# A change to a kernel

A Trainium2 kernel in raw Bass. Each change is traced through the code before it is run; then its result is given, and at the end why.

## The inputs

From the reference program:

~~~python
kernel_name = 'mk_flamingo_gated_d1_seqx_r4_f5d648'
~~~

The reference program's inputs, by name, type and shape:

~~~text
x: float32 [4, 512, 256]
ctx_2048: float32 [4, 512, 512]
g_xattn: float32 [1]
g_ffn: float32 [1]
L0_xattn_w_qkv: float32 [768, 256]
L0_xattn_w_proj: float32 [256, 256]
L0_xattn_b_proj: float32 [256]
L0_ffn_router_w: float32 [256, 8]
L0_ffn_w1: float32 [8, 256, 1024]
L0_ffn_w2: float32 [8, 1024, 256]
L0_ffn_bias: float32 [1, 1, 256]
~~~

## The kernel

This version passes the check below. Parts that the changes do not touch are left out, as marked.

~~~python
from contextlib import ExitStack
import concourse.bass as bass
from concourse import mybir
ALU = mybir.AluOpType
ACT = mybir.ActivationFunctionType
F32 = mybir.dt.float32
F32R = mybir.dt.float32r
BF16 = mybir.dt.bfloat16
U32 = mybir.dt.uint32
I32 = mybir.dt.int32
AX_X = mybir.AxisListType.X
P = 128
B, T, C = 4, 512, 256
H, D = 16, 16
TC = 512
NKEY = TC + T
KT = NKEY // P
QT = T // P
G, HG = 4, 4
NGROUP = B * G
E, F, TOPK = 8, 1024, 2
EW = 32
NTOK = B * T
CAP = NTOK // E
SLOTS = TOPK * CAP
NSLOT = E * SLOTS
ROW = C + TOPK + 1
NPART = 3
PAIRS = [(0, 0), (0, 1), (0, 2), (1, 0), (1, 1), (2, 0)]
KROWS = len(PAIRS) * D
AROWS = KROWS + NPART
EPS = 1e-5
ROOT_SEED = 1597463007.0
NEWTON = 3
NORM_LINKS = 7 + 3 * NEWTON
NOBODY = 1 << 20
DROPPED = 1 << 16
SLOTS_PER_GROUP = 16
STEPS = NGROUP * SLOTS_PER_GROUP
PERIOD = G * SLOTS_PER_GROUP
LEAD = 24
TURN = PERIOD - LEAD
UNITS_AFTER = {B - 2: (2, 2, 2, 2, 2), B - 1: (2, 2, 2, 4, 4)}
NP = 4
# ... lines 45 to 69 left out
ROUTE_AT = {7: ["attn_t0"], 8: ["attn_t1"], 10: ["proj0"], 11: ["stats0"], 12: ["proj1"],
# ... lines 71 to 74 left out
LAST_EARLY = {STEPS - 23: "last_t0", STEPS - 19: "last_proj0", STEPS + 2: "last_proj_2", STEPS + 6: "last_proj_3"}
LAST_ROUTE_AT = {7: ["last_t1"], 8: ["last_proj1", "variance"] + ["newton"] * NEWTON + ["norm0", "norm1"],
                 9: ["last_x1_t"], 10: ["router", "router_t", "softmax", "top2", "expert_of", "ranks", "scatter"]}
SHARED = ("last_t0", "last_t1", "turn_out", "turn_max", "attn_t0", "attn_t1", "proj0", "proj1", "x1_t0", "x1_t1", "router", "router_t",
          "ranks")
TURNS = 2 * G + 9
class Tally:
    def __init__(self):
        self.n, self.reg, self.per = 0, None, 0
    def step(self, m=1):
        self.n += m
    def at(self, d=0):
        return self.n + d if self.reg is None else self.reg * self.per + (self.n + d)
    def begin(self, reg, per):
        self.reg, self.per, self.n0 = reg, per, self.n
    def end(self, turns):
        assert self.n - self.n0 == self.per, (self.n - self.n0, self.per)
        self.n, self.reg = self.n0 + self.per * turns, None
def build(nc, x_in, ctx_kT, ctx_v, g_x, g_f, w_qkvT, w_projT, b_proj, router_w, w1, w2, bias, out):
    stack = ExitStack()
    phase1 = ExitStack()
    phase2 = ExitStack()
    def sb(name, shape, dt, where=stack):
        return where.enter_context(nc.sbuf_tensor(name, shape, dt))
    def sem(name):
        return stack.enter_context(nc.semaphore(name))
    with stack:
# ... lines 102 to 108 left out
        tanh_g = sb("tanh_g", [P, 2], F32)
        b_row = sb("b_row", [P, C], F32)
        bias_row = sb("bias_row", [P, C], F32)
        x_sb = sb("x_sb", [P, B * QT, C], F32)
# ... lines 113 to 115 left out
        meanvar = sb("meanvar", [P, B * QT, 2], F32)
        rstd = sb("rstd", [P, B * QT], F32)
        var = sb("var", [P, B * QT], F32)
        held_p = sb("held_p", [P, 10], F32)
        held = sb("held", [P, 2], F32)
# ... lines 121 to 127 left out
        o_natT = sb("o_natT", [P, 2, T], F32, phase1)
        w_p = sb("w_p", [P, 2, C], F32, phase1)
        w_r = sb("w_r", [P, 2, EW], F32, phase1)
        lgT = sb("logits_T", [P, P], F32, phase1)
        xd = sb("xd", [P, QT, ROW], F32, phase1)
        x1T = sb("x1T", [P, 2, T], F32, phase1)
        rden = sb("rden", [P, QT, HG], F32, phase1)
        mx = sb("mx", [P, 2, SLOTS_PER_GROUP], F32, phase1)
        neg_m = sb("neg_m", [SLOTS_PER_GROUP, P], F32, phase1)
        neg_parts = sb("neg_parts", [SLOTS_PER_GROUP, NPART, P], BF16, phase1)
        lmax = sb("lmax", [P, QT], F32, phase1)
        lshift = sb("lshift", [P, QT, E], F32, phase1)
        lexp = sb("lexp", [P, QT, E], F32, phase1)
# ... lines 141 to 146 left out
        hot_sum = sb("hot_sum", [P, TOPK * E], F32, phase1)
        carry = sb("carry", [P, TOPK * E], BF16, phase1)
        pos = sb("pos", [P, QT, TOPK * E], F32, phase1)
        over = sb("over", [P, QT, TOPK * E], F32, phase1)
        slot_f = sb("slot_f", [P, QT, TOPK], F32, phase1)
        slot_u = sb("slot_u", [P, QT, TOPK], U32, phase1)
        parts = sb("parts", [P, NPART, 4, T], BF16, phase1)
        c_parts = sb("c_parts", [P, NPART, 2, T], BF16, phase1)
        empty = sb("empty", [P, ROW], F32, phase1)
        with ExitStack() as early:
            xn = sb("xn", [P, QT, C], F32, early)
            xnT = sb("xnT", [P, 2, T], F32, early)
            w_qkv = sb("w_qkv", [P, 2, 3 * C], F32, early)
            qk = sb("qk", [P, 4, T], F32, early)
            ctxk = sb("ctxk", [P, 2, T], F32, early)
        pexp = [sb(f"pexp{i}", [P, HG, T], F32, phase1) for i in range(NP)]
        phase1.close()
        w1_p = [[sb(f"w1_{h}0", [P, 2, F], F32R, phase2) for h in ("hi", "lo")]]
        w2_p = [[sb(f"w2_{h}0", [P, F // P, C], F32R, phase2) for h in ("hi", "lo")]]
        w1_raw.append(sb("w1_raw1", [P, 2, F], F32, phase2))
        w2_raw.append(sb("w2_raw1", [P, F // P, C], F32, phase2))
# ... lines 168 to 176 left out
        ps = stack.enter_context(nc.psum_tensor("ps", [P, 8, 512], F32))
        q_dram = nc.dram_tensor("q_parts", (B, NPART, C, T), BF16, kind="Internal").ap()
        k_dram = nc.dram_tensor("k_parts", (B, NPART, C, NKEY), BF16, kind="Internal").ap()
        slot_dram = nc.dram_tensor("slot_rows", (NSLOT, ROW), F32, kind="Internal").ap()
        chain_v, chain_p = sem("chain_v"), sem("chain_p")
# ... lines 182 to 189 left out
        parts_done, cparts_done = [sem("q_parts_done"), sem("k_parts_done")], sem("cparts_done")
        parts_out, cparts_out = [sem("q_parts_stored"), sem("k_parts_stored")], sem("cparts_stored")
        xb_done = sem("xb_done")
# ... lines 193 to 196 left out
        st_ready, exp_done = sem("scores_ready"), sem("exp_done")
        pv_done, o_copied = sem("pv_done"), sem("o_copied")
        v_set = sem("v_set")
        misc_ready, misc_free = sem("misc_ready"), sem("misc_free")
        shift_done = sem("shift_parts_done")
        x1_done, xd_done = sem("x1_done"), sem("xd_done")
        last_ready, x1T_done = sem("last_ready"), sem("x1T_done")
        lexp_done, hot_done, slot_done = sem("lexp_done"), sem("hot_done"), sem("slot_done")
        res_done, res_out, scattered = sem("residual_done"), sem("residual_stored"), sem("scattered")
        w_raw_in = [sem(f"w_raw_in{i}") for i in range(2)]
        xe_in = [sem(f"xe_in{i}") for i in range(2)]
        xeT_ready, xeT_done = sem("xeT_ready"), sem("xeT_done")
        w_hi, w1_lo, w2_lo = sem("w_hi"), sem("w1_lo"), sem("w2_lo")
# ... lines 210 to 212 left out
        xd_free = sem("xd_free")
        def bank(i, n=1):
            return ps[:, i, :] if n == 1 else ps[:, i:i + n, :]
        def pieces(x):
            flat = x[:, :, :].rearrange("p a b -> p (a b)")
            return [flat[:, 0:F], flat[:, F:2 * F]]
        def scores_bank(c, j):
            return bank(j if c > STEPS - LEAD and c % 2 else 4 + j)
        MISC = bank(7)
        SPE = SLOTS // P
        FT = F // P
        def run_steps(eng, steps, tallies, turn=TURN):
            steps(0, turn)
            with eng.Fori(0, B - 1) as i:
                for t, per in tallies:
                    t.begin(i, per)
                steps(turn, turn + PERIOD, i)
                for t, per in tallies:
                    t.end(B - 1)
            steps(turn + PERIOD * (B - 1), STEPS + PERIOD)
# ... lines 233 to 236 left out
            def load_ctxk(b):
                sp.wait_ge(cparts_done, b + 1)
                sp.dma_start(ctxk[:, :, :], ctx_kT[b].rearrange("(m p) t -> p m t", p=P)).then_inc(ctxk_in, 16)
            def store_ctx(b):
                sp.wait_ge(cparts_done, b + 2)
                for i in range(NPART):
                    sp.dma_start(k_dram[b, i, :, 0:TC].rearrange("(m p) t -> p m t", p=P),
                                 c_parts[:, i, :, :]).then_inc(cparts_out, 16)
                if b + 1 < B:
                    load_ctxk(b + 1)
            def store_qk(b):
                for half, dram in enumerate((q_dram[b], k_dram[b, :, :, TC:NKEY])):
                    sp.wait_ge(parts_done[half], b + 2)
                    for i in range(NPART):
                        sp.dma_start(dram[i].rearrange("(m p) t -> p m t", p=P),
                                     parts[:, i, 2 * half:2 * half + 2, :]).then_inc(parts_out[half], 16)
            def wait_stored(b):
                sp.wait_ge(cparts_out, 3 * 16 * (b + 2))
                for half in range(2):
                    sp.wait_ge(parts_out[half], 3 * 16 * (b + 2))
            def fill_slots(piece):
                n = NSLOT // P // 4
                sp.wait_ge(empty_done, 1)
                sp.dma_start(slot_dram.rearrange("(n p) c -> p n c", p=P)[:, piece * n:(piece + 1) * n, :],
                             empty[:, :].rearrange("p (o c) -> p o c", o=1).to_broadcast([P, n, ROW])) \
                    .then_inc(empty_out, 16)
            def shift_rows(g):
                sp.wait_ge(shift_done, shifts.at())
                for i in range(NPART):
                    sp.dma_start(q6[KROWS + i:KROWS + i + 1, HG * g:HG * (g + 1), :]
                                 .rearrange("o h (q t) -> o (h q) t", t=P),
                                 neg_parts[:, i, :]).then_inc(shift_in[g], 16)
            def load_weights(e, k):
                sp.dma_start(w1_raw[k][:, :, :], w1[bass.ds(e, 1)].rearrange("a (k p) f -> p (a k) f", p=P)) \
                    .then_inc(w_raw_in[k], 16)
                sp.dma_start(w2_raw[k][:, :, :], w2[bass.ds(e, 1)].rearrange("a (k p) c -> p (a k) c", p=P)) \
                    .then_inc(w_raw_in[k], 16)
            def load_rows(e, k):
                sp.dma_start(xe[k][:, :, :], slot_dram[bass.ds(e * SLOTS, SLOTS), :]
                             .rearrange("(s p) c -> p s c", p=P)).then_inc(xe_in[k], 16)
            def load_group(b, g):
                for r, (pq, pk) in enumerate(PAIRS):
                    sp.dma_start(q6[r * D:(r + 1) * D, HG * g:HG * (g + 1), :],
                                 q_dram[bass.ds(b, 1), pq, HG * D * g:HG * D * (g + 1), :]
                                 .rearrange("a (h d) t -> d (a h) t", d=D)).then_inc(qk_in[g], 16)
                    sp.dma_start(k6[r * D:(r + 1) * D, HG * g:HG * (g + 1), :],
                                 k_dram[bass.ds(b, 1), pk, HG * D * g:HG * D * (g + 1), :]
                                 .rearrange("a (h d) t -> d (a h) t", d=D)).then_inc(qk_in[g], 16)
# ... lines 285 to 323 left out
            def steps(c0, c1, i=0):
                for c in range(c0, c1):
                    for what, n in steps_at(c):
                        if what == "scores":
                            st.step(2)
                        elif what == "load":
                            sp.wait_ge(st_ready, st.at(-4))
                            load_group(i + n // G, n % G)
                        elif what == "turn_max":
                            shifts.step()
                            shift_rows(n % G)
# ... lines 335 to 341 left out
            def reload(n, k):
                sp.wait_ge(w1_lo, n * 2 + 2)
                sp.wait_ge(w2_lo, n * 2 + 2)
                load_weights(n + 2, k)
                sp.wait_ge(y_done, (n + 1) * SPE + 2)
                load_rows(n + 2, k)
# ... lines 348 to 352 left out
        def _(pool):
            link_n = Tally()
            def link(ins):
                ins.then_inc(chain_p, 1)
                link_n.step()
                pool.wait_ge(chain_p, link_n.at())
            def touch(k):
                return pool.tensor_tensor(held_p[:, k:k + 1], held_p[:, 9:10], held_p[:, 9:10], ALU.mult)
            def hold(k):
                touch(k).then_inc(chain_p, 1)
                link_n.step()
            def copy(dst, src):
                names = {2: "p (a) -> p a", 3: "p (a b) -> p a b", 4: "p (a b c) -> p a b c"}[len(src.shape)]
                units = {k: 1 for k in "abc"[:len(src.shape) - 2]}
                one = held_p[0:src.shape[0], 9:10].rearrange(names, **units)
                return pool.tensor_tensor(dst, src, one.to_broadcast(list(src.shape)), ALU.mult)
            def spread(row, n):
                return row[:, :].rearrange("p (o c) -> p o c", o=1).to_broadcast([P, n, C])
# ... lines 371 to 391 left out
            def batch(b):
                pool.wait_ge(ctxk_in, (b + 1) * 16)
                pool.wait_ge(cparts_out, (b + 1) * (3 * 16))
                link(copy(c_parts[:, 0], ctxk[:, :, :]))
                link(pool.tensor_tensor(ctxk[:, :, :], ctxk[:, :, :], c_parts[:, 0], ALU.subtract))
                link(copy(c_parts[:, 1], ctxk[:, :, :]))
                pool.tensor_tensor(c_parts[:, 2], ctxk[:, :, :], c_parts[:, 1], ALU.subtract) \
                    .then_inc(cparts_done, 1)
            pv, turn, rt = Tally(), Tally(), Tally()
            def set_v(b, g):
                for half in range(2):
                    ins = copy(
                        v_ones[:, half * QT:(half + 1) * QT, HG * g:HG * (g + 1), 0:D],
                        v_stash[:, half, bass.ds(b, 1), :, HG * D * g:HG * D * (g + 1)]
                        .rearrange("p o t (h d) -> p (o t) h d", d=D))
                ins.then_inc(v_set, 1)
            def cut_max():
                pool.wait_ge(misc_free, turn.at())
                link(copy(neg_parts[:, 0, :], neg_m[:, :]))
                link(pool.tensor_tensor(neg_m[:, :], neg_m[:, :], neg_parts[:, 0, :], ALU.subtract))
                link(copy(neg_parts[:, 1, :], neg_m[:, :]))
                pool.tensor_tensor(neg_parts[:, 2, :], neg_m[:, :], neg_parts[:, 1, :], ALU.subtract) \
                    .then_inc(shift_done, 1)
            def last_part(b):
                pool.wait_ge(middle_done, b + 1)
                pool.tensor_tensor(parts[:, 2, 0:2, :], qk[:, 0:2, :], parts[:, 1, 0:2, :], ALU.subtract) \
                    .then_inc(parts_done[0], 1)
# ... lines 419 to 437 left out
            pool.wait_ge(xn_done, B)
            pool.tensor_tensor(x_sb[:, :, :], x_sb[:, :, :], spread(b_row, B * QT), ALU.add).then_inc(xb_done, 1)
            def cut_w1(n, k):
                for j, (lo, raw, hi) in enumerate(zip(pieces(w1_p[k][1]), pieces(w1_raw[k]), pieces(w1_p[k][0]))):
                    pool.wait_ge(w_hi, n * 4 + (j + 1))
                    pool.tensor_tensor(lo, raw, hi, ALU.subtract).then_inc(w1_lo, 1)
            def steps(c0, c1, i=0):
                for c in range(c0, c1):
                    for what, n in steps_at(c):
                        if what in SHARED:
                            turn.step()
                        if what == "norm1" and c >= STEPS:
                            cut_w1(0, 0)
                        if what == "values":
                            pv.step()
                        elif what == "set_v":
                            pool.wait_ge(pv_done, pv.at(-1 - 2 * KT))
                            set_v(i + n // G, n % G)
                        elif what == "turn_max":
                            pool.wait_ge(shift_in[(n - 1) % G], (i + ((n - 1) // G + 1)) * (16 * NPART))
                            cut_max()
                        elif what == "scatter":
                            rt.step()
                            pool.wait_ge(empty_out, 4 * 16)
                            pool.wait_ge(slot_done, rt.at())
                            hold(0)
                            for t in range(QT):
                                for k in range(TOPK):
                                    pool.indirect_dma_start(
                                        out=slot_dram, out_offset=bass.IndirectOffsetOnAxis(
                                            ap=slot_u[:, t, k:k + 1], axis=0),
                                        in_=xd[:, t, :], in_offset=None,
                                        bounds_check=NSLOT - 1, oob_is_err=False).then_inc(scattered, 16)
                            pool.wait_ge(xd_done, rt.at())
                            rows = x_sb[:, bass.ds(i * QT + n * QT, QT), :]
                            pool.tensor_tensor(rows, rows, spread(bias_row, QT), ALU.add).then_inc(res_done, 1)
                            pool.wait_ge(res_done, rt.at())
                            hold(1)
                            pool.dma_start(out[bass.ds(i * T + n * T, T), :].rearrange("(q p) c -> p q c", p=P),
                                           rows).then_inc(res_out, 16)
                            pool.wait_ge(scattered, rt.at() * (QT * TOPK * 16))
                            touch(2).then_inc(xd_free, 1)
            run_steps(pool, steps, [(pv, G * KT), (turn, TURNS), (rt, 1), (link_n, 3 * G + 2)])
            def add_rows(n, k):
                pool.wait_ge(tok_done, n + 1)
                link(touch(8))
                for s in range(SPE):
                    pool.wait_ge(y_done, n * SPE + (s + 3))
                    hold(3 + s)
                    pool.indirect_dma_start(
                        out=out, out_offset=bass.IndirectOffsetOnAxis(ap=tok_u[k][:, s:s + 1], axis=0),
                        in_=y_sb[k][:, s, :], in_offset=None, bounds_check=NTOK - 1, oob_is_err=False,
                        compute_op=ALU.add).then_inc(added, 16)
                pool.wait_ge(added, n * (SPE * 16) + SPE * 16)
                touch(7).then_inc(rows_added, 1)
# ... lines 493 to 503 left out
        @block.scalar
        def _(act):
            act.sem_inc(qkv_out, 6)
            act.sem_inc(h_out, 4)
            act.wait_ge(gate_in, 32)
            act.activation(tanh_g[:, :], gates[:, :], ACT.Tanh).then_inc(gates_done, 1)
            st, kt_n, turn, oc, rt, tmax = (Tally() for _ in range(6))
            def evict(dst, scale=1.0, src=MISC):
                turn.step()
                act.wait_ge(misc_ready, turn.at())
                return act.activation(dst, src, ACT.Copy, scale=scale).then_inc(misc_free, 1)
            def cut_high(n, k):
                act.wait_ge(w_raw_in[k], (n - k) * 16 + 32)
                for raw, part in ((w1_raw, w1_p), (w2_raw, w2_p)):
                    for hi, src in zip(pieces(part[k][0]), pieces(raw[k])):
                        act.activation(hi, src, ACT.Copy).then_inc(w_hi, 1)
            def turn_max():
                tmax.step()
                evict(neg_m[:, :], -1.0, MISC[0:SLOTS_PER_GROUP, 0:P])
            def project(b, last=False):
                for k in range(2):
                    act.wait_ge(xnT_ready, b * 2 + (k + 1))
                    act.activation(xnT[:, k, :], bank(6 + k), ACT.Copy).then_inc(xnT_done, 1)
                for j in range(2):
                    act.wait_ge(qkv_ready, b * 6 + (j + 1))
                    act.activation(v_stash[:, 1, bass.ds(b, 1), 2 * j:2 * j + 2, :].rearrange("p o t c -> p (o t c)"),
                                   bank(6 + j), ACT.Copy).then_inc(qkv_out, 1)
                for m in range(4):
                    if m % 2 == 0:
# ... lines 533 to 536 left out
                    act.activation(qk[:, m, :], bank(4 + m % 2), ACT.Copy, scale=scale)
                    act.activation(parts[:, 0, m, :], bank(4 + m % 2), ACT.Copy, scale=scale).then_inc(qkv_out, 1)
                    if m == 2:
                        act.wait_ge(high_done, b + 1)
                        act.activation(parts[:, 1, 0:2, :], qk[:, 0:2, :], ACT.Copy).then_inc(middle_done, 1)
                        if last:
                            turn_max()
# ... lines 544 to 546 left out
            def steps(c0, c1, i=0):
                for c in range(c0, c1):
                    for what, n in steps_at(c):
                        if what == "scores":
                            kt, pair = c % SLOTS_PER_GROUP // 2, c % 2
                            buf = pexp[kt % NP]
                            if pair == 0:
                                kt_n.step()
                                if c >= 2 * NP:
                                    act.wait_ge(pv_done, kt_n.at(-NP))
                            for j in range(2):
                                st.step()
                                act.wait_ge(st_ready, st.at())
                                act.activation(buf[:, 2 * pair + j, :], scores_bank(c, j), ACT.Exp).then_inc(exp_done, 1)
                        elif what == "copy_out":
                            oc.step()
                            act.wait_ge(pv_done, oc.at() * KT)
                            act.wait_ge(misc_ready, turn.at())
                            act.activation(o_t[:, :], bank(6), ACT.Copy).then_inc(o_copied, 1)
                        elif what == "turn_max":
                            act.wait_ge(shift_done, tmax.at())
                            turn_max()
                        elif what in ("attn_t0", "attn_t1"):
                            evict(o_natT[:, int(what[-1]), :])
                        elif what in ("last_t0", "last_t1"):
                            evict(o_natT[:, int(what[-1]), :])
                        elif what in ("x1_t0", "x1_t1"):
                            evict(x1T[:, int(what[-1]), :])
                        elif what == "router":
                            evict(lgT[:, :], src=MISC[:, 0:P])
                        elif what == "last_x1_t":
                            act.wait_ge(last_ready, 3)
                            act.activation(x1T[:, 0, :], bank(4), ACT.Copy).then_inc(x1T_done, 1)
                        elif what in SHARED:
                            turn.step()
                        elif what == "softmax":
                            rt.step()
                            act.wait_ge(misc_free, turn.at())
                            act.activation(lexp[:, :, :], lshift[:, :, :], ACT.Exp).then_inc(lexp_done, 1)
                        if what == "last_t1":
                            cut_high(0, 0)
            for half in range(2):
                act.wait_ge(parts_done[half], B + 1)
            act.wait_ge(cparts_done, B + 1)
            run_steps(act, steps, [(st, 2 * PERIOD), (kt_n, G * KT), (turn, TURNS), (oc, G), (rt, 1), (tmax, G)])
            def hidden(n):
                for f in range(FT):
                    act.wait_ge(h_ready, n * FT + (f + 1))
                    act.wait_ge(hid_done, n * FT + (f + 1))
                    act.activation(hid[:, f % 4, :], bank(2 + f % 4), ACT.Gelu_apprx_tanh).then_inc(h_out, 1)
                    act.wait_ge(h_out, n * FT + (f + 5))
                    act.activation(hid_p[0][:, f, :], hid[:, f % 4, :], ACT.Copy).then_inc(hhi_done, 1)
            hidden(0)
            with act.Fori(0, (E - 2) // 2) as j:
# ... lines 601 to 607 left out
        def _(dve):
            link_n = Tally()
            def link(ins):
                ins.then_inc(chain_v, 1)
                link_n.step()
                dve.wait_ge(chain_v, link_n.at())
            def hold():
                dve.tensor_copy(held[:, 0:1], held[:, 1:2]).then_inc(chain_v, 1)
                link_n.step()
            def x_row(b, t):
                return x_sb[:, bass.ds(b * QT + t, 1), :].rearrange("p o c -> p (o c)")
            def moments(slots, row):
                for t in slots:
                    ins = dve.bn_stats(stats[:, t, :], row(t))
                return ins
            def variance(slots):
                hold()
                for t in slots:
                    ins = dve.bn_aggr(meanvar[:, t, :], stats[:, t, :])
                link(ins)
                at = slice(slots[0], slots[-1] + 1)
                link(dve.tensor_scalar(var[:, at], meanvar[:, at, 1], EPS, None, ALU.add))
                link(dve.tensor_scalar(rstd[:, at].bitcast(I32), var[:, at].bitcast(I32), -0.5, ROOT_SEED,
                                       ALU.mult, ALU.add))
            def newton(slots):
                at = slice(slots[0], slots[-1] + 1)
                link(dve.scalar_tensor_tensor(out=root_t[:, at], in0=rstd[:, at], scalar=-0.5, in1=rstd[:, at],
                                              op0=ALU.mult, op1=ALU.mult))
                link(dve.tensor_tensor(root_t[:, at], root_t[:, at], var[:, at], ALU.mult))
                link(dve.scalar_tensor_tensor(out=rstd[:, at], in0=root_t[:, at], scalar=1.5, in1=rstd[:, at],
                                              op0=ALU.add, op1=ALU.mult))
            def normalise(dst, b, tiles, slot=0):
                for t in tiles:
                    ins = dve.tensor_scalar(dst[:, t, 0:C], x_row(b, t), meanvar[:, slot + t, 0:1],
                                            rstd[:, slot + t:slot + t + 1], ALU.subtract, ALU.mult)
                return ins
            def norms_of(slots):
                link(moments(slots, lambda t: x_sb[:, t, :]))
                variance(slots)
                for _ in range(NEWTON):
                    newton(slots)
            def cut_q(b):
                dve.wait_ge(qkv_out, b * 6 + 10)
                dve.tensor_tensor(qk[:, 0:2, :], qk[:, 0:2, :], parts[:, 0, 0:2, :], ALU.subtract) \
                    .then_inc(high_done, 1)
            def cut_k(b):
                dve.wait_ge(qkv_out, b * 6 + 12)
                x = qk[:, 2:4, :]
                link(dve.tensor_tensor(x, x, parts[:, 0, 2:4, :], ALU.subtract))
                link(dve.tensor_copy(parts[:, 1, 2:4, :], x))
                dve.tensor_tensor(parts[:, 2, 2:4, :], x, parts[:, 1, 2:4, :], ALU.subtract) \
                    .then_inc(parts_done[1], 1)
            unit, turn, rt = Tally(), Tally(), Tally()
            def row_max(u):
                unit.step()
                dve.wait_ge(s_ready, unit.at())
                group, j = u // SLOTS_PER_GROUP, u % SLOTS_PER_GROUP
                dve.reduce_max(mx[:, group % 2, j:j + 1], bank(2 * (u % 2), 2).rearrange("p a t -> p (a t)"),
                               AX_X).then_inc(max_done, 1)
            def normalise_next(b):
                for t in range(QT):
                    slot = b * QT + t
                    ins = dve.tensor_scalar(xn[:, t, :], x_row(b, t), at_slot(meanvar[:, :, 0], slot),
                                            at_slot(rstd, slot), ALU.subtract, ALU.mult)
                ins.then_inc(xn_done, 1)
            def at_slot(x, slot):
                return x[:, bass.ds(slot, 1)]
            def next_batch(b):
                dve.wait_ge(xnT_ready, (b + 1) * 2)
                normalise_next(b + 1)
# ... lines 678 to 705 left out
            def wait_turn():
                turn.step()
                dve.wait_ge(misc_ready, turn.at())
            def per_row(x, n, shape):
                return x.rearrange("p (q o) -> p q o", o=1).to_broadcast(shape)
            def steps(c0, c1, i=0):
                for c in range(c0, c1):
                    for what, n in steps_at(c):
                        if what == "max":
                            row_max(n)
                        elif what == "turn_out":
# ... lines 717 to 719 left out
                            g = n % G
                            dve.tensor_tensor(
                                o_nat[:, :, HG * D * g:HG * D * (g + 1)].rearrange("p q (h d) -> p q h d", d=D),
                                o4[:, :, :, 0:D],
                                rden[:, :, :].rearrange("p q (h o) -> p q h o", o=1).to_broadcast([P, QT, HG, D]),
                                ALU.mult).then_inc(misc_free, 1)
                        elif what in ("proj0", "proj1"):
                            wait_turn()
                            j = int(what[-1])
                            rows = x_sb[:, bass.ds((i + n) * QT + 2 * j, 2), :].rearrange("p o c -> p (o c)")
                            dve.wait_ge(xb_done, 1)
                            dve.scalar_tensor_tensor(out=rows, in0=MISC, scalar=tanh_g[:, 0:1], in1=rows,
                                                     op0=ALU.mult, op1=ALU.add).then_inc(misc_free, 1)
                        elif what == "last_proj1":
                            for j in range(2):
                                rows = x_sb[:, n * QT + 2 * j:n * QT + 2 * j + 2, :]
                                dve.wait_ge(last_ready, j + 1)
                                link(dve.scalar_tensor_tensor(out=rows, in0=bank(2 - 2 * j, 2)[:, :, 0:C], scalar=tanh_g[:, 0:1], in1=rows,
                                                              op0=ALU.mult, op1=ALU.add))
# ... lines 739 to 741 left out
                        elif what == "last_x1_t":
                            dve.wait_ge(last_ready, 4)
                            dve.tensor_copy(x1T[:, 1, :], bank(5)).then_inc(x1T_done, 1)
                            cut_w2(0, 0, 0)
                            cut_w2(0, 0, 1)
                        elif what in ("stats0", "stats1"):
                            dve.wait_ge(misc_free, turn.at())
                            hold()
                            half = int(what[-1])
                            ins = moments(range(2 * half, 2 * half + 2), lambda t: x_row(i + n, t))
                            if half:
                                link(ins)
                        elif what == "variance":
                            variance(range(QT))
                        elif what == "newton":
                            newton(range(QT))
                        elif what == "norm0":
                            rt.step()
                            dve.wait_ge(xd_free, rt.at())
                            normalise(xd, i + n, (0, 1))
                        elif what == "norm1":
                            normalise(xd, i + n, (2, 3)).then_inc(x1_done, 1)
                        elif what == "router_t":
                            wait_turn()
                            lg = MISC[:, 0:P].rearrange("p (q e) -> p q e", e=EW)[:, :, 0:E]
                            link(dve.tensor_reduce(lmax[:, :], lg, AX_X, ALU.max))
                            dve.tensor_tensor(lshift[:, :, :], lg, per_row(lmax[:, :], E, [P, QT, E]),
                                              ALU.subtract).then_inc(misc_free, 1)
                        elif what == "top2":
                            dve.wait_ge(lexp_done, rt.at())
                            link(dve.tensor_reduce(lsum[:, :], lexp[:, :, :], AX_X, ALU.add))
                            link(dve.reciprocal(lsum[:, :], lsum[:, :]))
# ... lines 774 to 794 left out
                        elif what == "ranks":
# ... lines 796 to 800 left out
                            dve.tensor_scalar(over[:, :, :], rk, float(CAP), float(DROPPED), ALU.is_ge, ALU.mult) \
                                .then_inc(misc_free, 1)
                            link(dve.tensor_reduce(hot_sum[:, :], hot[:, :, :].rearrange("p q n -> p n q"),
                                                   AX_X, ALU.add))
                            dve.wait_ge(misc_free, turn.at())
                            dve.tensor_tensor(carry[:, :], carry[:, :], hot_sum[:, :], ALU.add)
                            link(dve.tensor_tensor(pos[:, :, :], pos[:, :, :], over[:, :, :], ALU.add))
# ... lines 808 to 812 left out
                            turn.step()
            def cut_w2(n, k, j):
                dve.wait_ge(w_hi, n * 4 + (j + 3))
                dve.tensor_tensor(pieces(w2_p[k][1])[j], pieces(w2_raw[k])[j], pieces(w2_p[k][0])[j],
                                  ALU.subtract).then_inc(w2_lo, 1)
            turn.step()
            run_steps(dve, steps, [(unit, PERIOD), (turn, TURNS), (rt, 1),
                                   (link_n, G + NORM_LINKS + 1 + 8 + 4)])
            def cut_rows(n, k):
                for c in range(2):
                    dve.wait_ge(xeT_ready, n * 2 + (c + 1))
                    link(dve.tensor_copy(xeT[0][:, c, :], bank(c)))
                    dve.tensor_tensor(xeT[1][:, c, :], bank(c), xeT[0][:, c, :], ALU.subtract).then_inc(xeT_done, 1)
                dve.wait_ge(rows_added, n + 1)
                dve.tensor_copy(tok_u[k][:, :], xe[k][:, :, ROW - 1]).then_inc(tok_done, 1)
            def results(n, k):
                for s in range(SPE):
                    dve.wait_ge(y_ready, n * SPE + (s + 1))
                    w = C + s * P // CAP
                    dve.tensor_scalar(y_sb[k][:, s, :], bank(6 + s % 2)[:, 0:C], xe[k][:, s, w:w + 1], None,
                                      ALU.mult).then_inc(y_done, 1)
            def hidden(n, k, first=False):
                for f in range(FT):
                    dve.wait_ge(hhi_done, n * FT + (f + 1))
                    dve.tensor_tensor(hid_p[1][:, f, :], hid[:, f % 4, :], hid_p[0][:, f, :], ALU.subtract) \
                        .then_inc(hid_done, 1)
                    if f in (1, 3) and not first:
                        cut_w2(n, k, f // 2)
            cut_rows(0, 0)
            hidden(0, 0, first=True)
            def expert(n, k):
                cut_rows(n, k)
                results(n - 1, 1 - k)
                hidden(n, k)
# ... lines 847 to 854 left out
        def _(pe):
# ... lines 856 to 858 left out
            def max_scores(u, i=0):
                g, j = u // SLOTS_PER_GROUP, u % SLOTS_PER_GROUP
                head, qt = g % G * HG + j // QT, j % QT
                if j == 0:
                    pe.wait_ge(qk_in[g % G], (i + (g // G + 1)) * (2 * 16 * len(PAIRS)))
                if u >= 2:
                    pe.wait_ge(max_done, unit.at(-1))
                for half in range(2):
                    mm = pe.matmul(bank(2 * (u % 2) + half), q6[0:KROWS, head, qt * P:(qt + 1) * P],
                                   k6[0:KROWS, head, half * 512:(half + 1) * 512], start=True, stop=True)
                mm.then_inc(s_ready, 1)
                unit.step()
            def take_turn(u=None):
                if u is None:
                    pe.wait_ge(misc_free, turn.at())
                turn.step()
            def turn_max(g, first=False):
                pe.wait_ge(max_done, group_units(g))
                take_turn(0 if first else None)
                pe.transpose(MISC[0:SLOTS_PER_GROUP, 0:P], mx[:, g % 2, :], ident[:, :]).then_inc(misc_ready, 1)
            tm = Tally()
            def group_units(g):
                tm.step()
                return tm.at() * SLOTS_PER_GROUP
            def project(b, counts=()):
                def units(point):
                    if counts:
                        for _ in range(counts[point]):
                            max_scores(unit.n)
# ... lines 888 to 917 left out
            def steps(c0, c1, i=0):
                for c in range(c0, c1):
                    s = c % SLOTS_PER_GROUP
                    for what, n in steps_at(c):
# ... lines 922 to 990 left out
                        elif what in ("last_proj0", "last_proj_2", "last_proj_3", "last_proj1"):
                            if what in ("last_proj0", "last_proj1"):
                                pe.wait_ge(misc_free, turn.at())
                                pe.wait_ge(consts_in, 4 * 16)
                            else:
                                pe.wait_ge(exp_done, 2 * STEPS)
                            half = int(what == "last_proj1")
                            tiles = {"last_proj0": (0, 1), "last_proj1": range(QT)}.get(what, (int(what[-1]),))
                            for t in tiles:
                                mm = pe.matmul(bank((2 + t) % QT)[:, 0:C], o_natT[:, half, t * P:(t + 1) * P],
                                               w_p[:, half, :], start=(half == 0), stop=(half == 1))
                                if half and t % 2:
                                    mm.then_inc(last_ready, 1)
                        elif what == "last_x1_t":
                            pe.wait_ge(x1_done, rt.at())
                            for k in range(2):
                                for q in range(QT):
                                    mm = pe.transpose(bank(4 + k)[:, q * P:(q + 1) * P], xd[:, q, k * P:(k + 1) * P],
                                                      ident[:, :])
                                mm.then_inc(last_ready, 1)
                        elif what == "router":
# ... lines 1012 to 1019 left out
                        elif what == "router_t":
                            take_turn()
                            pe.transpose(MISC[:, 0:P], lgT[:, :], ident[:, :]).then_inc(misc_ready, 1)
                        elif what == "ranks":
                            take_turn()
# ... lines 1025 to 1033 left out
            def to_out(c):
                return -1 if c < STEPS else 0
            run_steps(pe, steps, [(unit, PERIOD), (st, 2 * PERIOD), (pv, G * KT), (turn, TURNS), (group, G),
                                  (rt, 1), (tm, G)])
            def rows(n, k):
                pe.wait_ge(xe_in[k], (n - k) * 8 + 16)
                for c in range(2):
                    for s in range(SPE):
                        mm = pe.transpose(bank(c)[:, s * P:(s + 1) * P], xe[k][:, s, c * P:(c + 1) * P], ident[:, :])
                    mm.then_inc(xeT_ready, 1)
            PASSES = [(0, 0), (0, 1), (1, 0)]
            def hidden(n, k):
                pe.wait_ge(w1_lo, n * 2 + 2)
                for f in range(FT):
                    pe.wait_ge(h_out, n * FT + (f + 1))
                    terms = [(c, a, b) for c in range(2) for a, b in PASSES]
                    for c, a, b in terms:
                        if f == 0 and (a, b) == PASSES[0]:
                            pe.wait_ge(xeT_done, n * 2 + (c + 1))
                        mm = pe.matmul(bank(2 + f % 4), w1_p[k][a][:, c, f * P:(f + 1) * P], xeT[b][:, c, :],
                                       start=(c, a, b) == terms[0], stop=(c, a, b) == terms[-1])
                    mm.then_inc(h_ready, 1)
            def results(n, k):
                pe.wait_ge(w2_lo, n * 2 + 2)
                for s in range(SPE):
                    pe.wait_ge(y_done, n * SPE + (s + 1))
                    terms = [(f, a, b) for f in range(FT) for a, b in PASSES]
                    for f, a, b in terms:
                        if s == 0 and (a, b) == PASSES[0]:
                            pe.wait_ge(hid_done, n * FT + (f + 5))
                        mm = pe.matmul(bank(6 + s % 2)[:, 0:C], hid_p[a][:, f, s * P:(s + 1) * P], w2_p[k][b][:, f, :],
                                       start=(f, a, b) == terms[0], stop=(f, a, b) == terms[-1])
                    mm.then_inc(y_ready, 1)
# ... lines 1067 to 1079 left out
_OUT = ((B, T, C), "float32")
def kernel(**inputs):
# ... lines 1082 to 1102 left out
    args = [nc.dram_tensor(k, v.shape, mybir.dt.from_np(v.dtype), kind="ExternalInput").ap()
            for k, v in arrays.items()]
    args.append(nc.dram_tensor("out", (NTOK, C), F32, kind="ExternalOutput").ap())
# ... lines 1106 to 1109 left out
~~~

## The check

Each version is built for the chip and then run in the instruction-level simulator with its race detector on. The run must end, and the outputs must be finite and agree with the reference within bounds. A version can fail by a data race, a semaphore race, a deadlock, NaN or inf, wrong values, a read of memory that it has not written, or a refusal by the build. The simulator fills memory that was never written with NaN and refuses most reads of bytes that still belong to an earlier tile.

## Change 1, to the kernel above

~~~diff
--- before.py
+++ after.py
@@ -32,7 +32,7 @@
 EPS = 1e-5
 ROOT_SEED = 1597463007.0
 NEWTON = 3
-NORM_LINKS = 7 + 3 * NEWTON
+NORM_LINKS = 8 + 3 * NEWTON
 NOBODY = 1 << 20
 DROPPED = 1 << 16
 SLOTS_PER_GROUP = 16
@@ -131,6 +131,7 @@
         lgT = sb("logits_T", [P, P], F32, phase1)
         xd = sb("xd", [P, QT, ROW], F32, phase1)
         x1T = sb("x1T", [P, 2, T], F32, phase1)
+        shift = sb("shift", [P, QT], F32, phase1)
         rden = sb("rden", [P, QT, HG], F32, phase1)
         mx = sb("mx", [P, 2, SLOTS_PER_GROUP], F32, phase1)
         neg_m = sb("neg_m", [SLOTS_PER_GROUP, P], F32, phase1)
@@ -150,6 +151,8 @@
         over = sb("over", [P, QT, TOPK * E], F32, phase1)
         slot_f = sb("slot_f", [P, QT, TOPK], F32, phase1)
         slot_u = sb("slot_u", [P, QT, TOPK], U32, phase1)
+        with ExitStack() as early:
+            prj = sb("prj", [P, 2, T], F32, early)
         parts = sb("parts", [P, NPART, 4, T], BF16, phase1)
         c_parts = sb("c_parts", [P, NPART, 2, T], BF16, phase1)
         empty = sb("empty", [P, ROW], F32, phase1)
@@ -157,8 +160,10 @@
             xn = sb("xn", [P, QT, C], F32, early)
             xnT = sb("xnT", [P, 2, T], F32, early)
             w_qkv = sb("w_qkv", [P, 2, 3 * C], F32, early)
+            sb("to_third", [P, HG * T - 6 * C], F32, early)
+            ctxk = sb("ctxk", [P, 2, T], F32, early)
+            sb("to_fourth", [P, 2, T], F32, early)
             qk = sb("qk", [P, 4, T], F32, early)
-            ctxk = sb("ctxk", [P, 2, T], F32, early)
         pexp = [sb(f"pexp{i}", [P, HG, T], F32, phase1) for i in range(NP)]
         phase1.close()
         w1_p = [[sb(f"w1_{h}0", [P, 2, F], F32R, phase2) for h in ("hi", "lo")]]
@@ -200,6 +205,7 @@
         misc_ready, misc_free = sem("misc_ready"), sem("misc_free")
         shift_done = sem("shift_parts_done")
         x1_done, xd_done = sem("x1_done"), sem("xd_done")
+        root_done, x1_added = sem("root_done"), sem("x1_added")
         last_ready, x1T_done = sem("last_ready"), sem("x1T_done")
         lexp_done, hot_done, slot_done = sem("lexp_done"), sem("hot_done"), sem("slot_done")
         res_done, res_out, scattered = sem("residual_done"), sem("residual_stored"), sem("scattered")
@@ -448,6 +454,13 @@
                             turn.step()
                         if what == "norm1" and c >= STEPS:
                             cut_w1(0, 0)
+                        if what in ("proj0", "proj1"):
+                            half = int(what[-1])
+                            rows = x_sb[:, bass.ds((i + n) * QT + 2 * half, 2), :].rearrange("p o c -> p (o c)")
+                            pool.wait_ge(xb_done, 1)
+                            pool.wait_ge(misc_free, turn.at())
+                            hold(3 + half)
+                            pool.tensor_tensor(rows, rows, prj[:, half, :], ALU.add).then_inc(x1_added, 1)
                         if what == "values":
                             pv.step()
                         elif what == "set_v":
@@ -469,6 +482,7 @@
                                         in_=xd[:, t, :], in_offset=None,
                                         bounds_check=NSLOT - 1, oob_is_err=False).then_inc(scattered, 16)
                             pool.wait_ge(xd_done, rt.at())
+                            hold(5)
                             rows = x_sb[:, bass.ds(i * QT + n * QT, QT), :]
                             pool.tensor_tensor(rows, rows, spread(bias_row, QT), ALU.add).then_inc(res_done, 1)
                             pool.wait_ge(res_done, rt.at())
@@ -477,7 +491,7 @@
                                            rows).then_inc(res_out, 16)
                             pool.wait_ge(scattered, rt.at() * (QT * TOPK * 16))
                             touch(2).then_inc(xd_free, 1)
-            run_steps(pool, steps, [(pv, G * KT), (turn, TURNS), (rt, 1), (link_n, 3 * G + 2)])
+            run_steps(pool, steps, [(pv, G * KT), (turn, TURNS), (rt, 1), (link_n, 3 * G + 5)])
             def add_rows(n, k):
                 pool.wait_ge(tok_done, n + 1)
                 link(touch(8))
@@ -507,11 +521,11 @@
             act.sem_inc(h_out, 4)
             act.wait_ge(gate_in, 32)
             act.activation(tanh_g[:, :], gates[:, :], ACT.Tanh).then_inc(gates_done, 1)
-            st, kt_n, turn, oc, rt, tmax = (Tally() for _ in range(6))
+            st, kt_n, turn, oc, rt, tmax, nt = (Tally() for _ in range(7))
             def evict(dst, scale=1.0, src=MISC):
                 turn.step()
                 act.wait_ge(misc_ready, turn.at())
-                return act.activation(dst, src, ACT.Copy, scale=scale).then_inc(misc_free, 1)
+                return act.activation(dst, src, ACT.Identity, scale=scale).then_inc(misc_free, 1)
             def cut_high(n, k):
                 act.wait_ge(w_raw_in[k], (n - k) * 16 + 32)
                 for raw, part in ((w1_raw, w1_p), (w2_raw, w2_p)):
@@ -552,6 +566,11 @@
                             buf = pexp[kt % NP]
                             if pair == 0:
                                 kt_n.step()
+                                if c == 4:
+                                    act.wait_ge(cparts_done, B + 1)
+                                if c == 6:
+                                    act.wait_ge(parts_done[0], B + 1)
+                                    act.wait_ge(parts_done[1], B + 1)
                                 if c >= 2 * NP:
                                     act.wait_ge(pv_done, kt_n.at(-NP))
                             for j in range(2):
@@ -572,6 +591,21 @@
                             evict(o_natT[:, int(what[-1]), :])
                         elif what in ("x1_t0", "x1_t1"):
                             evict(x1T[:, int(what[-1]), :])
+                        elif what in ("proj0", "proj1"):
+                            evict(prj[:, int(what[-1]), :], scale=tanh_g[:, 0:1])
+                        elif what in ("norm0", "norm1"):
+                            if what == "norm0":
+                                nt.step()
+                                act.wait_ge(root_done, nt.at())
+                                act.wait_ge(xd_free, nt.at())
+                            if what == "norm0" or c < STEPS:
+                                for t in ((0, 1) if what == "norm0" else (2, 3)):
+                                    ins = act.activation(
+                                        xd[:, t, 0:C],
+                                        x_sb[:, bass.ds((i + n) * QT + t, 1), :].rearrange("p o c -> p (o c)"),
+                                        ACT.Identity, bias=shift[:, t:t + 1], scale=rstd[:, t:t + 1])
+                                if what == "norm1" or c >= STEPS:
+                                    ins.then_inc(x1_done, 1)
                         elif what == "router":
                             evict(lgT[:, :], src=MISC[:, 0:P])
                         elif what == "last_x1_t":
@@ -585,10 +619,8 @@
                             act.activation(lexp[:, :, :], lshift[:, :, :], ACT.Exp).then_inc(lexp_done, 1)
                         if what == "last_t1":
                             cut_high(0, 0)
-            for half in range(2):
-                act.wait_ge(parts_done[half], B + 1)
-            act.wait_ge(cparts_done, B + 1)
-            run_steps(act, steps, [(st, 2 * PERIOD), (kt_n, G * KT), (turn, TURNS), (oc, G), (rt, 1), (tmax, G)])
+            run_steps(act, steps, [(st, 2 * PERIOD), (kt_n, G * KT), (turn, TURNS), (oc, G), (rt, 1), (tmax, G),
+                                   (nt, 1)])
             def hidden(n):
                 for f in range(FT):
                     act.wait_ge(h_ready, n * FT + (f + 1))
@@ -657,7 +689,7 @@
                 link(dve.tensor_copy(parts[:, 1, 2:4, :], x))
                 dve.tensor_tensor(parts[:, 2, 2:4, :], x, parts[:, 1, 2:4, :], ALU.subtract) \
                     .then_inc(parts_done[1], 1)
-            unit, turn, rt = Tally(), Tally(), Tally()
+            unit, turn, rt, xa = (Tally() for _ in range(4))
             def row_max(u):
                 unit.step()
                 dve.wait_ge(s_ready, unit.at())
@@ -723,13 +755,6 @@
                                 o4[:, :, :, 0:D],
                                 rden[:, :, :].rearrange("p q (h o) -> p q h o", o=1).to_broadcast([P, QT, HG, D]),
                                 ALU.mult).then_inc(misc_free, 1)
-                        elif what in ("proj0", "proj1"):
-                            wait_turn()
-                            j = int(what[-1])
-                            rows = x_sb[:, bass.ds((i + n) * QT + 2 * j, 2), :].rearrange("p o c -> p (o c)")
-                            dve.wait_ge(xb_done, 1)
-                            dve.scalar_tensor_tensor(out=rows, in0=MISC, scalar=tanh_g[:, 0:1], in1=rows,
-                                                     op0=ALU.mult, op1=ALU.add).then_inc(misc_free, 1)
                         elif what == "last_proj1":
                             for j in range(2):
                                 rows = x_sb[:, n * QT + 2 * j:n * QT + 2 * j + 2, :]
@@ -745,22 +770,24 @@
                             cut_w2(0, 0, 0)
                             cut_w2(0, 0, 1)
                         elif what in ("stats0", "stats1"):
-                            dve.wait_ge(misc_free, turn.at())
+                            xa.step()
+                            dve.wait_ge(x1_added, xa.at())
                             hold()
                             half = int(what[-1])
-                            ins = moments(range(2 * half, 2 * half + 2), lambda t: x_row(i + n, t))
-                            if half:
-                                link(ins)
+                            link(moments(range(2 * half, 2 * half + 2), lambda t: x_row(i + n, t)))
                         elif what == "variance":
                             variance(range(QT))
                         elif what == "newton":
                             newton(range(QT))
                         elif what == "norm0":
                             rt.step()
+                            dve.scalar_tensor_tensor(out=shift[:, :], in0=meanvar[:, 0:QT, 0], scalar=-1.0,
+                                                     in1=rstd[:, 0:QT], op0=ALU.mult, op1=ALU.mult) \
+                                .then_inc(root_done, 1)
+                        elif what == "norm1" and c >= STEPS:
                             dve.wait_ge(xd_free, rt.at())
-                            normalise(xd, i + n, (0, 1))
-                        elif what == "norm1":
-                            normalise(xd, i + n, (2, 3)).then_inc(x1_done, 1)
+                            hold()
+                            normalise(xd, n, (2, 3)).then_inc(x1_done, 1)
                         elif what == "router_t":
                             wait_turn()
                             lg = MISC[:, 0:P].rearrange("p (q e) -> p q e", e=EW)[:, :, 0:E]
@@ -816,7 +843,7 @@
                 dve.tensor_tensor(pieces(w2_p[k][1])[j], pieces(w2_raw[k])[j], pieces(w2_p[k][0])[j],
                                   ALU.subtract).then_inc(w2_lo, 1)
             turn.step()
-            run_steps(dve, steps, [(unit, PERIOD), (turn, TURNS), (rt, 1),
+            run_steps(dve, steps, [(unit, PERIOD), (turn, TURNS), (rt, 1), (xa, 2),
                                    (link_n, G + NORM_LINKS + 1 + 8 + 4)])
             def cut_rows(n, k):
                 for c in range(2):
@@ -1002,7 +1029,7 @@
                                 if half and t % 2:
                                     mm.then_inc(last_ready, 1)
                         elif what == "last_x1_t":
-                            pe.wait_ge(x1_done, rt.at())
+                            pe.wait_ge(x1_done, rt.at(1))
                             for k in range(2):
                                 for q in range(QT):
                                     mm = pe.transpose(bank(4 + k)[:, q * P:(q + 1) * P], xd[:, q, k * P:(k + 1) * P],
~~~

### Trace

1. The diff, in order.
 - `NORM_LINKS` goes from 16 to 17. `shift` [P, 4] F32 is new.
 - `prj` [P, 2, 512] F32 is put in a stack that closes before `parts` is allocated.
 - The early buffers are reordered, with two pads.
 - `root_done` and `x1_added` are new semaphores.
 - Pool adds `prj` to `x_sb` at `proj0/1` and gains `hold(5)`. Its `link_n` period grows by 3.
 - ACT gets `nt`, Identity evictions, three waits moved to c==4 and c==6, `prj` evictions and the `xd` normalisation.
 - DVE loses its proj block, gains `xa`, links both stats, writes `shift`, and normalises tiles 2, 3 only in the tail.
 - PE waits `x1_done` at `rt.at(1)`.

2. Early layout. Each `pexp` is 4*512*4 = 8192 B per partition.
 - xn 4096 + xnT 4096 lie under pexp0.
 - w_qkv 6144 + to_third (2048-1536)*4 = 2048 lie under pexp1.
 - ctxk 4096 + to_fourth 4096 lie under pexp2, and qk 8192 under pexp3.
 - The pads exist to align these pairs. Peak early use is 32768 B, equal to the four pexp buffers. Only `shift`, 16 B of data, adds to phase1.

3. Does ACT now overwrite an early buffer that is still in use? `kt = c % 16 // 2`, so c=0 writes pexp0, c=2 pexp1, c=4 pexp2 and c=6 pexp3.
 - pexp0 and pexp1 cover xn, xnT and w_qkv, which PE reads in projection. The scores matmul that raises `st_ready` is later on PE, and the Trainium skill states that matmuls complete in program order. Hence `act.wait_ge(st_ready, st.at())` orders those reads.
 - pexp2 covers ctxk. Pool's last use raises `cparts_done`, and c==4 waits for B+1.
 - pexp3 covers qk. The last readers are Pool's `last_part` (`parts_done[0]`) and DVE's `cut_k` (`parts_done[1]`), both waited for at c==6.
 - TURN is 40, so c=4 and c=6 are in the prologue, ahead of the loop. These writes are ordered.

4. What lies under `prj`? It is 4096 B, and `parts` takes the same start: `parts[:, 0]` is 4*512*2 = 4096 B. So `prj` aliases the high parts exactly.
 - ACT writes `parts[:, 0]` itself.
 - DVE reads it in `cut_q` and `cut_k`. `cut_k` raises `parts_done[1]` after its links and `cut_q` precedes `high_done`; ACT has waited on both.
 - `store_qk` DMAs read it too. They finish at `parts_out`, awaited by `wait_stored` on SP.
 - Could the last batch's store still run at the first `prj` write? Where SP calls `wait_stored` is left out. The first `proj0` follows all of batch 0's attention, with loads ordered through SP, `qk_in`, PE and `misc_ready`. If SP passes the last `wait_stored` before its step loop, the chain is complete; the printed lines do not show that call. This stays a residual risk, with no failure shown.

5. `proj0/1` turns. PE's turn raises `misc_ready`; ACT's `evict` steps `turn`, waits, writes `prj[:, half, :]` (512 columns, one bank) and raises `misc_free`.
 - On ACT the new branch precedes `elif what in SHARED`, so the turn is stepped once.
 - Pool steps `turn` at the top, then waits `misc_free` at that count. PE takes the next turn only after the preceding free, so another increment cannot meet it.
 - DVE loses its `wait_turn`. Its remaining step comes from the branch whose end is the printed `turn.step()`; its head is left out, and `TURNS` is asserted in `end`.
 - The removed waits were `misc_ready` (now on ACT) and `xb_done` (now on Pool).

6. Is the operand form legal? `scale=tanh_g[:, 0:1]` is a [P,1] pointer for an ACTIVATE, and Identity takes bias and scale. ACT may read PSUM; Pool reads only SBUF `prj` and `x_sb`. `tanh_g` is written by ACT at the start with `gates_done`; its use comes after many waits on engines in the projection phase. No illegal operand is seen.

7. Is Pool's add ordered on both sides? `xb_done` covers its own earlier write of `x_sb`. `x1_added` rises twice a batch and `xa` steps at stats0 and stats1: waits 1, 2 for batch 0, 3, 4 for batch 1, and 5, 6 for batch 2. The next batch's `prj` write follows `root_done`, which ACT waited for and which follows those additions. Reuse is safe.

8. Counts.
 - DVE: stats0 and stats1 each hold and link, 4; variance 4; newton 9; total 17. The `hold` in the tail's norm1 lies past the loop, which ends at c=232 while STEPS is 256.
 - Pool: hold(3), hold(4), hold(5) give 3G+5. held_p columns 3 to 5 exist among ten.

9. Normalisation. `shift = -mean * rstd`, and Identity gives x*rstd - mean*rstd, the same value apart from rounding.
 - `rstd` and `meanvar` have passed links before `shift` is computed. ACT waits `root_done` at 1, 2, 3, 4.
 - ACT waits `xd_free` at the counts DVE used for `rt`, so the initial credit still serves.
 - Is `shift` or `rstd` overwritten while norm1 reads it? `x1_done` follows tiles 2, 3, then PE, router turns and DVE's `router_t` come before the next batch's variance. ACT is strict FIFO by the Trainium skill, so tiles 0, 1 finish before the later increment.

10. Tail. Three increments come from batches 0 to 2, one from ACT's norm0, one from DVE's norm1: 5. PE's `rt` is 4 and waits for 5, so both writers are required, in either order. DVE waits `xd_free` itself for tiles 2, 3. Rows of `x_sb` come from DVE's `last_proj1`; ACT sees them through `root_done`.

11. Could the new cross-engine chain stall? The chain is PE turn, ACT evict, Pool add, DVE stats and root, ACT norm, PE transpose. All engines walk the same `steps_at` order, and each wait names an earlier item. Pool's scatter of a batch needs `slot_done` and `xd_done` of that batch, both earlier than the next `proj0`. No cycle appears. Pool's residual add follows `xd_done`, which descends from ACT's reads of `x_sb`.

12. Weighing. Counts, aliases and handovers are closed by printed lines except the last store of `parts`. The riskiest new access is ACT's `prj` eviction over `parts[:, 0]`; `act.wait_ge(parts_done[1], B + 1)` closes the compute side, and the store side relies on `wait_stored` ahead of the loads. A pass is forecast, with a race there as the main alternative.

Verdict before the run: it passes the check (chance of passing: 80 in 100).

### Result

The version passed the check.

## Why change 1 passed

A near version failed with a data race:

~~~text
RaceCondition: Single-core race (core 0)
WRITE(held) without proper synchronization with prior op WRITE(held) which is DVE instruction #201, but this WRITE is only synchronized with DVE instructions through #200.
Prior Instruction I-2982 : DVE TensorCopy wait:S[x1_added]>=R[DVE_tmp_2979] out=[dt.float32@held_set:[[2, 128], [1, 1]]] in=[dt.float32@held_set+1:[[2, 128], [1, 1]]]  update:S[chain_v]++1
Current Instruction I-3012 : DVE TensorCopy wait:S[x1_added]>=R[DVE_tmp_3009] out=[dt.float32@held_set:[[2, 128], [1, 1]]] in=[dt.float32@held_set+1:[[2, 128], [1, 1]]]  update:S[chain_v]++1
~~~

From that version to this one:

~~~diff
--- before.py
+++ after.py
@@ -33,5 +33,5 @@
 ROOT_SEED = 1597463007.0
 NEWTON = 3
-NORM_LINKS = 7 + 3 * NEWTON
+NORM_LINKS = 8 + 3 * NEWTON
 NOBODY = 1 << 20
 DROPPED = 1 << 16
@@ -460,4 +460,5 @@
                             pool.wait_ge(xb_done, 1)
                             pool.wait_ge(misc_free, turn.at())
+                            hold(3 + half)
                             pool.tensor_tensor(rows, rows, prj[:, half, :], ALU.add).then_inc(x1_added, 1)
                         if what == "values":
@@ -482,4 +483,5 @@
                                         bounds_check=NSLOT - 1, oob_is_err=False).then_inc(scattered, 16)
                             pool.wait_ge(xd_done, rt.at())
+                            hold(5)
                             rows = x_sb[:, bass.ds(i * QT + n * QT, QT), :]
                             pool.tensor_tensor(rows, rows, spread(bias_row, QT), ALU.add).then_inc(res_done, 1)
@@ -490,5 +492,5 @@
                             pool.wait_ge(scattered, rt.at() * (QT * TOPK * 16))
                             touch(2).then_inc(xd_free, 1)
-            run_steps(pool, steps, [(pv, G * KT), (turn, TURNS), (rt, 1), (link_n, 3 * G + 2)])
+            run_steps(pool, steps, [(pv, G * KT), (turn, TURNS), (rt, 1), (link_n, 3 * G + 5)])
             def add_rows(n, k):
                 pool.wait_ge(tok_done, n + 1)
@@ -773,7 +775,5 @@
                             hold()
                             half = int(what[-1])
-                            ins = moments(range(2 * half, 2 * half + 2), lambda t: x_row(i + n, t))
-                            if half:
-                                link(ins)
+                            link(moments(range(2 * half, 2 * half + 2), lambda t: x_row(i + n, t)))
                         elif what == "variance":
                             variance(range(QT))
~~~

The easiest place to break is DVE's scratch `held[:, 0:1]`. `hold()` writes it and raises `chain_v` but waits for nothing. Both stats items call it, so stats1's write must be ordered after stats0's by some wait between them.

In the passing kernel before the change, DVE itself ran `proj1`, listed at 12 after `stats0` at 11, and raised `misc_free`. `dve.wait_ge(misc_free, turn.at())` before the next `hold()` therefore covered DVE's earlier work. The change moves that work to ACT and Pool. `x1_added` is raised by Pool, and nothing in the chain behind it here (PE's `proj1`, ACT's eviction, Pool's add) had waited for DVE's earlier `hold()` or for anything later on DVE, so waiting on it does not prove that this `hold()` completed.

The near version kept `if half: link(ins)`. Its message names the pair: I-2982 and I-3012, both DVE TensorCopy into `held`, both waiting on `x1_added`, the second synchronized only through #200 while the first is #201.

The version that passed has `link(moments(...))` in both halves. `link` waits for `chain_v` at a count that includes the hold, and `NORM_LINKS` rises from 16 to 17 to match. The rule comes from the message and the code; the Trainium skill also says that Vector read-after-write without a semaphore is unsafe. The Pool holds differ too, but the message says nothing about them.

On a chip. No chip run of this version is shown, and a pass in the simulator leaves that open.

The trace in hindsight. No step reached the deciding point. Step 8 recounted the links correctly (4 + 4 + 9 = 17) but took stats0's new link as a number, not as the wait between two `held` writes. Step 7 tested `x1_added` for Pool's data and not for DVE's own scratch.

Step 12 is false in "closed by printed lines except the last store of `parts`": the order of the two holds was never traced. Step 5's list, "The removed waits were", omits `dve.wait_ge(misc_free, turn.at())` in the stats branch, the wait that mattered.

Step 4's doubt about `wait_stored` rested on left-out lines, as did step 11's common order from `steps_at` and PE's `rt` in step 10. The pass settles these for the simulator only.

To carry over. When work leaves an engine and a wait on that engine's own increment becomes a wait on another engine's, check every scratch write the old wait also ordered, such as repeated `hold()` writes to one column.
